# Deep-layer attention scores: mask seeding of the two score banks reworked into 64-row tile products, with the mask tables extended to match

A Trainium2 kernel in raw Bass, reviewed for correctness before it was run.

## The reference

~~~python
import numpy as np
import jax
import jax.numpy as jnp
def _softmax(x, axis=-1):
    return jax.nn.softmax(x, axis=axis)
def _gelu(x):
    return jax.nn.gelu(x, approximate=True)
def _silu(x):
    return jax.nn.silu(x)
def _sigmoid(x):
    return jax.nn.sigmoid(x)
def _layernorm(x, axis=-1, eps=1e-05):
    m = jnp.mean(x, axis=axis, keepdims=True)
    v = jnp.var(x, axis=axis, keepdims=True)
    return (x - m) / jnp.sqrt(v + eps)
def _scatter_add(tgt, idx, src, axis=0):
    return tgt.at[idx].add(src)
def _segment_sum(src, seg, n):
    return jax.ops.segment_sum(src, seg, n)
kernel_name = 'mk_seq_preln_d1_jaxref_r8_d6c5cf'
def setup_inputs(seed: int=0):
    np.random.seed(seed)
    _w = jnp.asarray
    def _L0_attn_setup():
        import jax, jax.numpy as jnp
        import numpy as np
        DIM = 128
        NUM_HEADS = 16
        HEAD_DIM = DIM // NUM_HEADS
        SCALE = HEAD_DIM ** (-0.5)
        WINDOW = 32
        EXT = WINDOW // 2
        B, N = (4, 512)
        def _local_attention(x, w_qkv, b_qkv, w_proj, b_proj):
            b, n, c = x.shape
            h, hd, w, e = (NUM_HEADS, HEAD_DIM, WINDOW, EXT)
            g = n // w
            kw_len = w + 2 * e
            qkv = (x @ w_qkv.T + b_qkv).reshape(b, n, 3, h, hd).transpose(2, 0, 3, 1, 4)
            q, k, v = (qkv[0], qkv[1], qkv[2])
            qw = q.reshape(b, h, g, w, hd)
            kp = jnp.pad(k, ((0, 0), (0, 0), (e, e), (0, 0)))
            vp = jnp.pad(v, ((0, 0), (0, 0), (e, e), (0, 0)))
            idx = jnp.arange(g)[:, None] * w + jnp.arange(kw_len)[None, :]
            kw = kp[:, :, idx]
            vw = vp[:, :, idx]
            dots = jnp.einsum('bhgqd,bhgkd->bhgqk', qw, kw) * SCALE
            pos = idx - e
            valid = (pos >= 0) & (pos < n)
            dots = jnp.where(valid[None, None, :, None, :], dots, -jnp.inf)
            attn = jax.nn.softmax(dots, axis=-1)
            out = jnp.einsum('bhgqk,bhgkd->bhgqd', attn, vw)
            out = out.reshape(b, h, n, hd).transpose(0, 2, 1, 3).reshape(b, n, c)
            return out @ w_proj.T + b_proj
        key = jax.random.key(seed)
        ks = jax.random.split(key, 5)
        x = jax.random.normal(ks[0], (B, N, DIM), dtype=jnp.float32)
        w_qkv = jax.random.normal(ks[1], (3 * DIM, DIM), dtype=jnp.float32) * 0.02
        b_qkv = jnp.zeros((3 * DIM,), dtype=jnp.float32)
        w_proj = jax.random.normal(ks[2], (DIM, DIM), dtype=jnp.float32) * 0.02
        b_proj = jnp.zeros((DIM,), dtype=jnp.float32)
        return {'x': x, 'w_qkv': w_qkv, 'b_qkv': b_qkv, 'w_proj': w_proj, 'b_proj': b_proj}
    _L0_attn_in = _L0_attn_setup()
    def _L0_ffn_setup():
        import jax, jax.numpy as jnp
        import numpy as np
        DIM = 128
        DEPTH = 6
        HEADS = 16
        DIM_HEAD = 64
        WINDOW = 32
        INNER = HEADS * DIM_HEAD
        DIM_INNER = int(DIM * 4 * 2 / 3)
        QK_SCALE = 8.0
        def shift_tokens(t):
            a, s = jnp.split(t, 2, -1)
            s = jnp.pad(s, ((0, 0), (1, 0), (0, 0)))[:, :-1]
            return jnp.concatenate([a, s], -1)
        def l2norm(t):
            return t / jnp.maximum(jnp.linalg.norm(t, axis=-1, keepdims=True), 1e-12)
        def rotate_half(x):
            x1, x2 = jnp.split(x, 2, -1)
            return jnp.concatenate([-x2, x1], -1)
        def rotary_tables(n):
            half = jnp.arange(0, DIM_HEAD, 2, dtype=jnp.float32)
            inv_freq = 1.0 / 10000.0 ** (half / DIM_HEAD)
            t = jnp.arange(n, dtype=jnp.float32)
            freqs = t[:, None] * inv_freq[None, :]
            freqs = jnp.concatenate([freqs, freqs], -1)
            base_scale = (half + 0.4 * DIM_HEAD) / (1.4 * DIM_HEAD)
            power = (t - n // 2) / (WINDOW // 2)
            scale = base_scale[None, :] ** power[:, None]
            scale = jnp.concatenate([scale, scale], -1)
            return (freqs, scale)
        def local_attention(q, k, v):
            b, h, n, d = q.shape
            w = WINDOW
            nw = n // w
            bq = q.reshape(b, h, nw, w, d)
            bk = k.reshape(b, h, nw, w, d)
            bv = v.reshape(b, h, nw, w, d)
            def look(t):
                p = jnp.pad(t, ((0, 0), (0, 0), (1, 0), (0, 0), (0, 0)))
                return jnp.concatenate([p[:, :, :nw], p[:, :, 1:]], axis=3)
            bk2, bv2 = (look(bk), look(bv))
            seq = jnp.arange(n).reshape(nw, w)
            seq_p = jnp.pad(seq, ((1, 0), (0, 0)), constant_values=-1)
            jt = jnp.concatenate([seq_p[:nw], seq_p[1:]], axis=1)
            it = seq[:, :, None]
            jb = jt[:, None, :]
            mask = (it < jb) | (it > jb + w) | (jb == -1)
            sim = jnp.einsum('bhwie,bhwje->bhwij', bq, bk2) * QK_SCALE
            sim = jnp.where(mask, -jnp.finfo(sim.dtype).max, sim)
            attn = jax.nn.softmax(sim, -1)
            out = jnp.einsum('bhwij,bhwje->bhwie', attn, bv2)
            return out.reshape(b, h, n, d)
        def attn_layer(x, Wqkv, qs, ksc, Wo):
            b, n, _ = x.shape
            qkv = x @ Wqkv
            q, k, v = jnp.split(qkv, 3, -1)
            sh = lambda t: t.reshape(b, n, HEADS, DIM_HEAD).transpose(0, 2, 1, 3)
            q, k, v = (sh(q), sh(k), sh(v))
            q = l2norm(q) * qs
            k = l2norm(k) * ksc
            freqs, scale = rotary_tables(n)
            cos, sin = (jnp.cos(freqs), jnp.sin(freqs))
            q = q * cos * scale + rotate_half(q) * sin * scale
            inv = 1.0 / scale
            k = k * cos * inv + rotate_half(k) * sin * inv
            out = local_attention(q, k, v)
            out = out.transpose(0, 2, 1, 3).reshape(b, n, INNER)
            return out @ Wo
        def ffn_layer(x, g, bln, W1, b1, W2, b2):
            mu = x.mean(-1, keepdims=True)
            var = ((x - mu) ** 2).mean(-1, keepdims=True)
            xn = (x - mu) / jnp.sqrt(var + 1e-05) * g + bln
            hg = xn @ W1 + b1
            a, gate = jnp.split(hg, 2, -1)
            return a * jax.nn.gelu(gate, approximate=False) @ W2 + b2
        key = jax.random.key(seed)
        ks = jax.random.split(key, 8)
        B, N = (2, 256)
        init = lambda k, shape: jax.random.normal(k, shape, jnp.float32) * 0.02
        return {'x': jax.random.normal(ks[0], (B, N, DIM), jnp.float32), 'Wqkv': init(ks[1], (DEPTH, DIM, 3 * INNER)), 'q_scale': jnp.ones((DEPTH, DIM_HEAD), jnp.float32), 'k_scale': jnp.ones((DEPTH, DIM_HEAD), jnp.float32), 'Wo': init(ks[2], (DEPTH, INNER, DIM)), 'ln_g': jnp.ones((DEPTH, DIM), jnp.float32), 'ln_b': jnp.zeros((DEPTH, DIM), jnp.float32), 'W1': init(ks[3], (DEPTH, DIM, 2 * DIM_INNER)), 'b1': jnp.zeros((DEPTH, 2 * DIM_INNER), jnp.float32), 'W2': init(ks[4], (DEPTH, DIM_INNER, DIM)), 'b2': jnp.zeros((DEPTH, DIM), jnp.float32)}
    _L0_ffn_in = _L0_ffn_setup()
    _d = {'L0_attn_x': _L0_attn_in['x'], 'L0_attn_w_qkv': _L0_attn_in['w_qkv'], 'L0_attn_b_qkv': _L0_attn_in['b_qkv'], 'L0_attn_w_proj': _L0_attn_in['w_proj'], 'L0_attn_b_proj': _L0_attn_in['b_proj'], 'L0_ffn_Wqkv': _L0_ffn_in['Wqkv'], 'L0_ffn_q_scale': _L0_ffn_in['q_scale'], 'L0_ffn_k_scale': _L0_ffn_in['k_scale'], 'L0_ffn_Wo': _L0_ffn_in['Wo'], 'L0_ffn_ln_g': _L0_ffn_in['ln_g'], 'L0_ffn_ln_b': _L0_ffn_in['ln_b'], 'L0_ffn_W1': _L0_ffn_in['W1'], 'L0_ffn_b1': _L0_ffn_in['b1'], 'L0_ffn_W2': _L0_ffn_in['W2'], 'L0_ffn_b2': _L0_ffn_in['b2']}
    _x0 = _d['L0_attn_x']
    _d['L0_attn_x'] = jax.random.normal(jax.random.fold_in(jax.random.key(seed), 1), (16, 256, 128), dtype=_x0.dtype)
    del _x0
    return _d
def reference(L0_attn_x, L0_attn_w_qkv, L0_attn_b_qkv, L0_attn_w_proj, L0_attn_b_proj, L0_ffn_Wqkv, L0_ffn_q_scale, L0_ffn_k_scale, L0_ffn_Wo, L0_ffn_ln_g, L0_ffn_ln_b, L0_ffn_W1, L0_ffn_b1, L0_ffn_W2, L0_ffn_b2):
    def _L0_attn_ref(x, w_qkv, b_qkv, w_proj, b_proj):
        import jax, jax.numpy as jnp
        import numpy as np
        DIM = 128
        NUM_HEADS = 16
        HEAD_DIM = DIM // NUM_HEADS
        SCALE = HEAD_DIM ** (-0.5)
        WINDOW = 32
        EXT = WINDOW // 2
        B, N = (4, 512)
        def _local_attention(x, w_qkv, b_qkv, w_proj, b_proj):
            b, n, c = x.shape
            h, hd, w, e = (NUM_HEADS, HEAD_DIM, WINDOW, EXT)
            g = n // w
            kw_len = w + 2 * e
            qkv = (x @ w_qkv.T + b_qkv).reshape(b, n, 3, h, hd).transpose(2, 0, 3, 1, 4)
            q, k, v = (qkv[0], qkv[1], qkv[2])
            qw = q.reshape(b, h, g, w, hd)
            kp = jnp.pad(k, ((0, 0), (0, 0), (e, e), (0, 0)))
            vp = jnp.pad(v, ((0, 0), (0, 0), (e, e), (0, 0)))
            idx = jnp.arange(g)[:, None] * w + jnp.arange(kw_len)[None, :]
            kw = kp[:, :, idx]
            vw = vp[:, :, idx]
            dots = jnp.einsum('bhgqd,bhgkd->bhgqk', qw, kw) * SCALE
            pos = idx - e
            valid = (pos >= 0) & (pos < n)
            dots = jnp.where(valid[None, None, :, None, :], dots, -jnp.inf)
            attn = jax.nn.softmax(dots, axis=-1)
            out = jnp.einsum('bhgqk,bhgkd->bhgqd', attn, vw)
            out = out.reshape(b, h, n, hd).transpose(0, 2, 1, 3).reshape(b, n, c)
            return out @ w_proj.T + b_proj
        return _local_attention(x, w_qkv, b_qkv, w_proj, b_proj)
    def _L0_ffn_ref(x, Wqkv, q_scale, k_scale, Wo, ln_g, ln_b, W1, b1, W2, b2):
        import jax, jax.numpy as jnp
        import numpy as np
        DIM = 128
        DEPTH = 6
        HEADS = 16
        DIM_HEAD = 64
        WINDOW = 32
        INNER = HEADS * DIM_HEAD
        DIM_INNER = int(DIM * 4 * 2 / 3)
        QK_SCALE = 8.0
        def shift_tokens(t):
            a, s = jnp.split(t, 2, -1)
            s = jnp.pad(s, ((0, 0), (1, 0), (0, 0)))[:, :-1]
            return jnp.concatenate([a, s], -1)
        def l2norm(t):
            return t / jnp.maximum(jnp.linalg.norm(t, axis=-1, keepdims=True), 1e-12)
        def rotate_half(x):
            x1, x2 = jnp.split(x, 2, -1)
            return jnp.concatenate([-x2, x1], -1)
        def rotary_tables(n):
            half = jnp.arange(0, DIM_HEAD, 2, dtype=jnp.float32)
            inv_freq = 1.0 / 10000.0 ** (half / DIM_HEAD)
            t = jnp.arange(n, dtype=jnp.float32)
            freqs = t[:, None] * inv_freq[None, :]
            freqs = jnp.concatenate([freqs, freqs], -1)
            base_scale = (half + 0.4 * DIM_HEAD) / (1.4 * DIM_HEAD)
            power = (t - n // 2) / (WINDOW // 2)
            scale = base_scale[None, :] ** power[:, None]
            scale = jnp.concatenate([scale, scale], -1)
            return (freqs, scale)
        def local_attention(q, k, v):
            b, h, n, d = q.shape
            w = WINDOW
            nw = n // w
            bq = q.reshape(b, h, nw, w, d)
            bk = k.reshape(b, h, nw, w, d)
            bv = v.reshape(b, h, nw, w, d)
            def look(t):
                p = jnp.pad(t, ((0, 0), (0, 0), (1, 0), (0, 0), (0, 0)))
                return jnp.concatenate([p[:, :, :nw], p[:, :, 1:]], axis=3)
            bk2, bv2 = (look(bk), look(bv))
            seq = jnp.arange(n).reshape(nw, w)
            seq_p = jnp.pad(seq, ((1, 0), (0, 0)), constant_values=-1)
            jt = jnp.concatenate([seq_p[:nw], seq_p[1:]], axis=1)
            it = seq[:, :, None]
            jb = jt[:, None, :]
            mask = (it < jb) | (it > jb + w) | (jb == -1)
            sim = jnp.einsum('bhwie,bhwje->bhwij', bq, bk2) * QK_SCALE
            sim = jnp.where(mask, -jnp.finfo(sim.dtype).max, sim)
            attn = jax.nn.softmax(sim, -1)
            out = jnp.einsum('bhwij,bhwje->bhwie', attn, bv2)
            return out.reshape(b, h, n, d)
        def attn_layer(x, Wqkv, qs, ksc, Wo):
            b, n, _ = x.shape
            qkv = x @ Wqkv
            q, k, v = jnp.split(qkv, 3, -1)
            sh = lambda t: t.reshape(b, n, HEADS, DIM_HEAD).transpose(0, 2, 1, 3)
            q, k, v = (sh(q), sh(k), sh(v))
            q = l2norm(q) * qs
            k = l2norm(k) * ksc
            freqs, scale = rotary_tables(n)
            cos, sin = (jnp.cos(freqs), jnp.sin(freqs))
            q = q * cos * scale + rotate_half(q) * sin * scale
            inv = 1.0 / scale
            k = k * cos * inv + rotate_half(k) * sin * inv
            out = local_attention(q, k, v)
            out = out.transpose(0, 2, 1, 3).reshape(b, n, INNER)
            return out @ Wo
        def ffn_layer(x, g, bln, W1, b1, W2, b2):
            mu = x.mean(-1, keepdims=True)
            var = ((x - mu) ** 2).mean(-1, keepdims=True)
            xn = (x - mu) / jnp.sqrt(var + 1e-05) * g + bln
            hg = xn @ W1 + b1
            a, gate = jnp.split(hg, 2, -1)
            return a * jax.nn.gelu(gate, approximate=False) @ W2 + b2
        for i in range(DEPTH):
            x = attn_layer(shift_tokens(x), Wqkv[i], q_scale[i], k_scale[i], Wo[i]) + x
            x = ffn_layer(shift_tokens(x), ln_g[i], ln_b[i], W1[i], b1[i], W2[i], b2[i]) + x
        return x
    x = L0_attn_x
    x = x + _L0_attn_ref(_layernorm(x, axis=-1), L0_attn_w_qkv, L0_attn_b_qkv, L0_attn_w_proj, L0_attn_b_proj)
    x = x + _L0_ffn_ref(_layernorm(x, axis=-1), L0_ffn_Wqkv, L0_ffn_q_scale, L0_ffn_k_scale, L0_ffn_Wo, L0_ffn_ln_g, L0_ffn_ln_b, L0_ffn_W1, L0_ffn_b1, L0_ffn_W2, L0_ffn_b2)
    return x
_drawn_inputs = setup_inputs
def setup_inputs(seed=0):
    import zlib
    import numpy as np
    out = dict(_drawn_inputs(seed))
    spreads = {'L0_attn_b_qkv': (0.0, 0.312),
     'L0_attn_b_proj': (0.0, 0.1),
     'L0_ffn_q_scale': (1.0, 0.6),
     'L0_ffn_k_scale': (1.0, 0.6),
     'L0_ffn_ln_g': (1.0, 0.6),
     'L0_ffn_ln_b': (0.0, 0.8),
     'L0_ffn_b1': (0.0, 0.8),
     'L0_ffn_b2': (0.0, 0.1)}
    factors = {'L0_attn_w_qkv': 8.0, 'L0_ffn_W1': 3.643, 'L0_ffn_W2': 3.567}
    for name, (base, spread) in spreads.items():
        noise = np.random.default_rng([zlib.crc32(name.encode()), seed]).standard_normal(out[name].shape)
        drawn = base * np.exp(spread * noise) if base else spread * noise
        out[name] = jnp.asarray(drawn.astype(out[name].dtype))
    for name, factor in factors.items():
        out[name] = (out[name] * factor).astype(out[name].dtype)
    return out
~~~

## The kernel before

This version passed the check below.

Parts that the change does not touch are left out, as marked.

~~~python
from contextlib import ExitStack
import numpy as np
import concourse.bass as bass
from concourse import mybir
ALU = mybir.AluOpType
ACT = mybir.ActivationFunctionType
F32 = mybir.dt.float32
BF16 = mybir.dt.bfloat16
I32 = mybir.dt.int32
AX_X = mybir.AxisListType.X
P = 128
SEQS, N_TOK, DIM = 16, 256, 128
TOKENS = SEQS * N_TOK
DEPTH = 6
HEADS, DIM_HEAD = 16, 64
INNER = HEADS * DIM_HEAD
DIM_INNER = int(DIM * 4 * 2 / 3)
HEAD_DIM0 = DIM // HEADS
SCALE0 = HEAD_DIM0 ** -0.5
QK_SCALE = 8.0
WINDOW = 32
BLOCK_Q = 64
BLOCK_K = BLOCK_Q + WINDOW
BLOCKS = N_TOK // BLOCK_Q
PADDED = N_TOK + WINDOW
QUADS = 8
UNIT = 512
UNITS = TOKENS // UNIT
LN_EPS = 1e-5
RSQRT_MAGIC = 1597463007.0
NEWTON_OPS = 11
PLACED = (48, 32)
PV_EXTRA = 6
FIRST_N = 2
F_CHUNKS = [(c * P, min(P, DIM_INNER - c * P)) for c in range(-(-DIM_INNER // P))]
NF = len(F_CHUNKS)
PAIRS = 4
WORK_BANKS = 3
WORK_RING = (
# ... lines 40 to 44 left out
PE_REACH = (-3, 2)
ACT_REACH = (-3, 2)
DVE_REACH = (-6, 2)
POOL_REACH = (-1, 2)
SP_REACH = (1, 1)
INSTANCES = DEPTH * SEQS
NORM_LAG = 3
STAGE = 512
STAGE_PIECES = 3 * INNER // STAGE
STAGE_FROM, SPLIT_FROM, LATE_AT, OUTER_AT = 0, 2, 11, 4
FIRST_STEPS = [
# ... lines 56 to 58 left out
STEPS = QUADS
EXP_LAG, PT_LAG, PV_LAG = 1, 2, 3
PROJECT_STEP = 3
INPUT_STEP = 4
DRAIN = PROJECT_STEP + 1
# ... lines 64 to 97 left out
class AttentionSems:
    def __init__(self, ctx, nc, tag):
        def sem(name):
            return ctx.enter_context(nc.semaphore(f"{tag}_{name}"))
# ... lines 102 to 104 left out
        self.work_free = sem("work_free")
        self.scores = sem("scores")
        self.row_max = sem("row_max")
        self.neg_max = sem("neg_max")
# ... lines 109 to 117 left out
def pe_credit(e, g, s):
    e.sem_inc(s.work_full, FIRST_N * g.items)
    e.sem_inc(s.scores, FIRST_N * 8)
    e.sem_inc(s.pt_full, FIRST_N * 8)
    e.sem_inc(s.pv_full, FIRST_N * 8)
# ... lines 123 to 137 left out
def pe_item(e, g, s, b, item, c, nxt):
# ... lines 139 to 146 left out
    if kind in ("Q", "K"):
        col = 0 if kind == "Q" else DIM
        tok = slice(g.lead, g.lead + N_TOK)
        mm = e.matmul(bank[:, 0:N_TOK], b.w0[:, col:col + P], b.x0[:, nxt, tok], start=True, stop=True)
    else:
        tok = slice(BLOCK_Q * u, BLOCK_Q * u + BLOCK_K)
        mm = e.matmul(bank[0:BLOCK_K, 0:DIM], b.x0[:, nxt, tok], b.w0[:, 2 * DIM:3 * DIM], start=True, stop=True)
    mm.then_inc(s.work_full, 1)
def pe_scores(e, g, s, b, m, c, par):
    t, row, rows, heads = quad_heads(g, m)
    bank = b.scores[m % 2]
    e.wait_ge(s.exps, c[8] + m - 1)
    if m == 0:
        e.wait_ge(s.work_read, c[g.acts] + g.acts)
    mask = b.maskb[:, t, :].unsqueeze(1).broadcast_to([P, 4, BLOCK_K])
    e.matmul(bank[:, 0:4 * BLOCK_K].rearrange("p (h k) -> p h k", h=4), b.identb[:, :], mask,
             start=True, stop=False, skip_group_check=True)
    r = slice(row, row + rows)
    for j, (slot, _) in enumerate(heads):
        for k in range(2):
            blk = 2 * t + k
            qs = slice(P * t + BLOCK_Q * k, P * t + BLOCK_Q * (k + 1))
            ks = slice(BLOCK_Q * blk, BLOCK_Q * blk + BLOCK_K)
            out = bank[64 * k:64 * k + 64, BLOCK_K * j:BLOCK_K * (j + 1)]
            last = e.matmul(out, b.q0[r, par, slot, qs], b.k0[r, par, ks], start=False, stop=j == 3, skip_group_check=True)
    last.then_inc(s.scores, 1)
def pe_transpose_probs(e, g, s, b, m, c):
    e.wait_ge(s.probs, c[8] + m + 1)
# ... lines 175 to 180 left out
def pe_values(e, g, s, b, m, c, par):
# ... lines 182 to 189 left out
    for k in range(2):
        for j in range(4):
            for quad, t, row, rows, heads in pair:
                slot, h = heads[j]
                blk = 2 * t + k
# ... lines 195 to 256 left out
def act_exp(e, g, s, b, m, c, par):
    t, row, rows, heads = quad_heads(g, m)
    e.wait_ge(s.neg_max, c[8] + m + 1)
    e.wait_ge(s.pt_full, c[8] + m - 3)
    for j, (_, h) in enumerate(heads):
        op = e.activation(b.probs[:, m % 4, j, :], b.scores[m % 2][:, BLOCK_K * j:BLOCK_K * (j + 1)], ACT.Exp,
                          bias=b.nmax0[:, m % 2, j:j + 1], scale=SCALE0, accum_out=b.den0[:, m % 4, j:j + 1])
    op.then_inc(s.exps, 1)
# ... lines 265 to 312 left out
def dve_max(e, g, s, b, m, c, par):
    t, row, rows, heads = quad_heads(g, m)
    e.wait_ge(s.scores, c[8] + m + 1)
    e.tensor_reduce(b.rmax[:, m % 2, :], b.scores[m % 2][:, 0:4 * BLOCK_K].rearrange("p (h k) -> p h k", h=4),
                    AX_X, ALU.max).then_inc(s.row_max, 1)
    e.wait_ge(s.row_max, c[8] + m + 1)
# ... lines 319 to 344 left out
def pool_normalise(e, g, s, b, m, c):
    e.wait_ge(s.recip, c[8] + m + 1)
    p = b.probs[:, m % 4, :, :]
    e.tensor_tensor(p, p, b.rden0[:, m % 4, :].unsqueeze(2).broadcast_to([P, 4, BLOCK_K]), ALU.mult).then_inc(s.probs, 1)
def pool_slot(e, g, s, b, n, prev, cur):
    c, cp, _ = counts(e, n, (8,))
# ... lines 351 to 373 left out
class DeepSems:
    def __init__(self, ctx, nc):
        def sem(name):
            return ctx.enter_context(nc.semaphore(f"deep_{name}"))
# ... lines 378 to 390 left out
        self.scaled = sem("scaled")
        self.scores = sem("scores")
        self.neg_max = sem("neg_max")
        self.shifted = sem("shifted")
# ... lines 395 to 429 left out
def pe_deep_credit(e, s):
    e.sem_inc(s.pj_full, FIRST_N * 8)
    e.sem_inc(s.t_full, FIRST_N * 8)
    e.sem_inc(s.v_full, FIRST_N * 4)
    e.sem_inc(s.scores, FIRST_N * PAIRS)
    e.sem_inc(s.shifted, FIRST_N * PAIRS)
    e.sem_inc(s.pt_full, FIRST_N * PAIRS)
# ... lines 437 to 476 left out
DEEP_PERS = (1, 2, NF, 4, 8, NEWTON_OPS) + PLACED
# ... lines 478 to 502 left out
                e.wait_ge(s.pj_free, c[8] + (u + 1))
            elif user == "t":
                e.wait_ge(s.t_copied, c[8] + (u + 1))
            elif user == "v":
                e.wait_ge(s.v_copied, c[4] + (u + 1))
            elif user == "out":
                e.wait_ge(s.residual, c[1] + 1)
            elif user == "mu":
                e.wait_ge(s.ff_var_kept, c[1] + 1)
            elif user == "rb":
                e.wait_ge(s.ff_normed, c[1] + 1)
            elif user == "up":
                e.wait_ge(s.ff_gated, c[NF] + (u + 1))
            else:
                e.wait_ge(s.ff_residual, c[1] + 1)
            return
def work_bank(b, kind, i):
    return b.work[ring_place(kind, i) % WORK_BANKS]
def three_products(e, out, x_parts, w_parts):
    (xh, xl), (wh, wl) = x_parts, w_parts
    e.matmul(out, xh, wh, start=True, stop=False)
    e.matmul(out, xh, wl, start=False, stop=False)
    return e.matmul(out, xl, wh, start=False, stop=True)
def pe_project_in(e, s, b, at, ahead, u):
    k = at(ahead)
    if not k.ok:
        return
    pe_wait_bank(e, s, at, "pj", u)
    t, isq, half = u // 4, (u // 2) % 2, u % 2
    tok = slice(WINDOW + P * t, WINDOW + P * (t + 1))
    col = (0 if isq else INNER) + 512 * half
    w = slice(col, col + 512)
    if u == 0:
        e.wait_ge(s.x_lo, k.c[2] + 2)
        if k.opens:
            e.wait_ge(s.att_ready, k.layer + 1)
    three_products(e, work_bank(b, "pj", u)[:, :], (b.xh[:, k.par, tok], b.xl[:, k.par, tok]),
                   (b.wh[k.layer % 2][:, w], b.wl[k.layer % 2][:, w])).then_inc(s.pj_full, 1)
def pe_values_in(e, s, b, at, ahead, i):
    k = at(ahead)
    if not k.ok:
        return
    pe_wait_bank(e, s, at, "v", i)
    t, half = divmod(i, 2)
    tok = slice(WINDOW + P * t, WINDOW + P * (t + 1))
    col = 2 * INNER + 512 * half
    w = slice(col, col + 512)
    if i == 0:
        e.wait_ge(s.x_lo, k.c[2] + 2)
        if k.opens:
            e.wait_ge(s.att_ready, k.layer + 1)
    three_products(e, work_bank(b, "v", i)[:, :], (b.xh[:, k.par, tok], b.xl[:, k.par, tok]),
                   (b.wh[k.layer % 2][:, w], b.wl[k.layer % 2][:, w])).then_inc(s.v_full, 1)
def pe_transpose(e, s, b, at, ahead, u):
    k = at(ahead)
    if not k.ok:
        return
    pe_wait_bank(e, s, at, "t", u)
    e.wait_ge(s.scaled, k.c[8] + (u + 1))
    for q in range(4):
        mm = e.transpose(work_bank(b, "t", u)[:, P * q:P * (q + 1)], b.rot[:, u, P * q:P * (q + 1)], b.ident[:, :])
    mm.then_inc(s.t_full, 1)
def pe_scores_of(e, s, b, at, ahead, p):
    k = at(ahead)
    if not k.ok:
        return
    t, half = divmod(p, 2)
    e.wait_ge(s.exps, k.c[4] + p)
    if half == 0:
        e.wait_ge(s.t_copied, k.c[8] + (4 * t + 4))
    mask = b.maskb[:, 2 + t, :].unsqueeze(1).broadcast_to([P, 4, BLOCK_K])
    for parity in range(2):
        e.matmul(b.scores[parity][:, 0:4 * BLOCK_K].rearrange("p (h k) -> p h k", h=4), b.identb[:, :], mask,
                 start=True, stop=False, skip_group_check=True)
    for j in range(4):
        for blk_half, parity in ((0, 0), (1, 1), (0, 1), (1, 0)):
            r = slice(64 * parity, 64 * parity + 64)
            blk, slot = 2 * t + blk_half, 4 * half + j
            mm = e.matmul(b.scores[parity][64 * blk_half:64 * blk_half + 64, BLOCK_K * j:BLOCK_K * (j + 1)],
                          b.q[r, slot, BLOCK_Q * blk:BLOCK_Q * (blk + 1)],
                          b.k[r, k.par, slot, BLOCK_Q * blk:BLOCK_Q * blk + BLOCK_K], start=False, stop=False,
                          skip_group_check=True)
    mm.then_inc(s.scores, 1)
def pe_shift(e, s, b, at, ahead, p):
    k = at(ahead)
    if not k.ok:
        return
    e.wait_ge(s.neg_max, k.c[4] + (p + 1))
    for parity in range(2):
        shift = b.nmax[:, p % 2, 4 * parity:4 * parity + 4].unsqueeze(2).broadcast_to([P, 4, BLOCK_K])
        mm = e.matmul(b.scores[parity][:, 0:4 * BLOCK_K].rearrange("p (h k) -> p h k", h=4), b.identb[:, :], shift,
                      start=False, stop=True, skip_group_check=True)
    mm.then_inc(s.shifted, 1)
def pe_transpose_probs_of(e, s, b, at, ahead, p):
    k = at(ahead)
    if not k.ok:
        return
    e.wait_ge(s.probs, k.c[4] + (p + 1))
    e.wait_ge(s.pt_copied, k.c[4] + p)
    for parity in range(2):
        for j in range(4):
            mm = e.transpose(b.pt[parity][0:BLOCK_K, P * j:P * (j + 1)], b.deep_probs[:, p % 2, 4 * parity + j, :], b.ident[:, :])
    mm.then_inc(s.pt_full, 1)
def pe_values_of(e, s, b, at, ahead, p):
    k = at(ahead)
    if not k.ok:
        return
    t, half = divmod(p, 2)
    e.wait_ge(s.pt_copied, k.c[4] + (p + 1))
    e.wait_ge(s.out_copied, k.c[4] + p)
    if half == 0:
        e.wait_ge(s.v_placed[t], k.c[PLACED[t]] + PLACED[t])
    for j in range(4):
        for blk_half in range(2):
            for parity in range(2):
                h, r = 8 * half + 2 * j + parity, slice(64 * parity, 64 * parity + 64)
                col = P * j + BLOCK_Q * blk_half
                mm = e.matmul(b.out[r, col:col + BLOCK_Q], b.v[:, k.par, 2 * t + blk_half, DIM_HEAD * h:DIM_HEAD * (h + 1)],
                              b.deep_ptf[:, p % 2, 512 * parity + col:512 * parity + col + BLOCK_Q], start=True, stop=True)
    mm.then_inc(s.pv_full, 1)
def pe_project_out(e, s, b, at, ahead):
    k = at(ahead)
    if not k.ok:
        return
    pe_wait_bank(e, s, at, "out", 0)
    e.wait_ge(s.out_copied, k.c[4] + PAIRS)
    if k.opens:
        e.wait_ge(s.wo_loaded, 16 * (k.layer + 1))
    out = work_bank(b, "out", 0)[:, 0:N_TOK]
    for chunk in range(INNER // P):
        mm = e.matmul(out, b.wo[k.layer % 2][:, chunk, :], b.ot8[:, chunk, :], start=chunk == 0, stop=chunk == INNER // P - 1)
    mm.then_inc(s.proj_full, 1)
def act_input_of(e, s, b, at, ahead):
    k = at(ahead)
    if not k.ok:
        return
    e.wait_ge(s.pj_full, k.c[8] - 8)
    e.wait_ge(s.v_full, k.c[4] - 4)
    if k.layer > 0:
        e.wait_ge(s.ff_residual, k.c[1] - SEQS + 1)
    e.activation(b.xh[0:64, k.par, WINDOW:PADDED], b.X[0:64, bass.ds(k.seq * N_TOK, N_TOK)], ACT.Copy).then_inc(s.x_hi, 1)
    e.activation(b.xh[64:P, k.par, WINDOW + 1:PADDED], b.X[64:P, bass.ds(k.seq * N_TOK, N_TOK - 1)], ACT.Copy).then_inc(s.x_hi, 1)
def act_square(e, s, b, at, ahead, u):
# ... lines 646 to 651 left out
def act_copy_t(e, s, b, at, ahead, u):
# ... lines 653 to 657 left out
    if isq and half == 0:
        e.wait_ge(s.scores, k.c[4] + (2 * t + 2 - PAIRS))
    if u == 0:
        e.wait_ge(s.scores, k.c[4] - PAIRS)
    src = work_bank(b, "t", u)[:, :].rearrange("p (h t) -> p h t", h=4)
    slots = slice(4 * half, 4 * half + 4)
    if isq:
        dst = b.q[:, slots, P * t:P * (t + 1)]
# ... lines 666 to 710 left out
def dve_rope(e, s, b, at, ahead, u):
# ... lines 712 to 717 left out
    pj = work_bank(b, "pj", u)[:, :].rearrange("p (h s d) -> p h s d", h=8, s=2)
    cos = table[:, t, first, :].rearrange("p (s d) -> p s d", s=2).unsqueeze(1).broadcast_to([P, 8, 2, 32])
    sin = table[:, t, first + 1, :].rearrange("p (s d) -> p s d", s=2).unsqueeze(1).broadcast_to([P, 8, 2, 32])
    e.wait_ge(s.sq_summed, k.c[8] + (u + 1))
    e.wait_ge(s.rotated, k.c[8] + (u - 1))
# ... lines 723 to 742 left out
def dve_max_of(e, s, b, at, ahead, p):
    k = at(ahead)
    if not k.ok:
        return
    e.wait_ge(s.scores, k.c[4] + (p + 1))
    e.wait_ge(s.shifted, k.c[4] + (p - 1))
    e.tensor_reduce(b.nmax[:, p % 2, :].rearrange("p (b h) -> p b h", b=2),
# ... lines 750 to 766 left out
def pool_input_of(e, s, b, at, ahead):
    k = at(ahead)
    if not k.ok:
        return
    for i, (r, d) in enumerate([(slice(0, 64), 0), (slice(64, P), 1)]):
        e.wait_ge(s.x_hi, k.c[2] + (i + 1))
        if i == 1:
# ... lines 774 to 784 left out
def pool_scale(e, s, b, at, ahead, u):
# ... lines 786 to 791 left out
    col = 2 * HEADS * t + HEADS * isq + 8 * half
    r = b.rs[:, col:col + 8].unsqueeze(2).broadcast_to([P, 8, DIM_HEAD])
    v = b.rot[:, u, :].rearrange("p (h d) -> p h d", h=8)
    e.tensor_tensor(v, v, r, ALU.mult).then_inc(s.scaled, 1)
def pool_normalise_of(e, s, b, at, ahead, p):
# ... lines 797 to 800 left out
    probs = b.deep_probs[:, p % 2, :, :]
    e.tensor_tensor(probs, probs, b.rden[:, p % 2, :].unsqueeze(2).broadcast_to([P, 8, BLOCK_K]), ALU.mult).then_inc(s.probs, 1)
def sp_place_values(e, s, b, at, ahead):
    k = at(ahead)
# ... lines 805 to 831 left out
def pe_ff_rstd(e, s, b, at, ahead):
# ... lines 833 to 837 left out
    for t in range(2):
        col = 4 * HEADS + t
        mm = e.matmul(work_bank(b, "rb", 0)[:, P * t:P * (t + 1)], b.rs[:, col:col + 1].broadcast_to([P, P]), b.ident[:, :],
                      start=True, stop=True)
    mm.then_inc(s.ff_rstd, 1)
# ... lines 843 to 929 left out
def dve_ff_residual(e, s, b, at, ahead):
# ... lines 931 to 933 left out
    e.wait_ge(s.ff_down, k.c[1] + 1)
    cols = slice(k.seq * N_TOK, (k.seq + 1) * N_TOK)
    x = b.X[:, cols]
    e.scalar_tensor_tensor(x, work_bank(b, "dn", 0)[:, 0:N_TOK], b.vecs[:, k.layer, 8:9], x, ALU.add, ALU.add).then_inc(s.ff_residual, 1)
def dve_outer(e, s, b, at, ahead):
# ... lines 939 to 942 left out
    if k.opens:
        e.wait_ge(s.outer_loaded, 16)
    cols = slice(k.seq * N_TOK, (k.seq + 1) * N_TOK)
    e.tensor_tensor(b.outer[:, cols], b.outer[:, cols], b.X[:, cols], ALU.add).then_inc(s.summed, 1)
def sp_stage_attention(e, s, b, layer, i):
# ... lines 948 to 954 left out
def pool_split_attention(e, s, b, layer, i):
# ... lines 956 to 965 left out
    if i == STAGE_PIECES - 1:
        e.wait_ge(s.scales_loaded, 16 * (layer + 1))
        e.wait_ge(s.att_split, number + 1)
        e.tensor_tensor(b.table[layer % 2], b.rope, b.qks_sb[:, :, :].unsqueeze(1).broadcast_to([P, 2, 4, DIM_HEAD]),
                        ALU.mult).then_inc(s.att_ready, 1)
def sp_late_weights(e, s, b, layer):
# ... lines 972 to 1152 left out
class NormSems:
    def __init__(self, ctx, nc, tag):
        def sem(name):
            return ctx.enter_context(nc.semaphore(f"{tag}_{name}"))
# ... lines 1157 to 1185 left out
            for t in range(4):
                v = 4 * (u - 1) + t
                mm = e.matmul(variances(b, 0 if u - 1 < UNITS // 2 else 1)[:, v:v + 1], b.sqc[:, (u - 1) % 2, P * t:P * (t + 1)], b.inv_dim[:, 0:1],
                              start=True, stop=True)
            mm.then_inc(s.variance, 1)
def variances(b, half):
    return b.bank[5 + half]
def stats_dve(e, s, b, base, base_newton, dst):
    for u in range(UNITS):
        e.wait_ge(s.mean, base + u + 1)
        if u == 0:
            e.wait_ge(s.normed, base + 0)
        e.tensor_tensor(unit(b.xc, u), unit(b.X1, u), b.bank[u % 2][:, :], ALU.subtract).then_inc(s.centred, 1)
        if u >= UNITS - 3:
            for i in range(4):
                rstd_dve(e, s, b, base, base_newton, 0, 4 * (u - UNITS + 3) + i)
    norm_dve_diag(e, s, b, base, base_newton + NEWTON_OPS + 1, 0, 0)
    norm_dve_diag(e, s, b, base + 1, base_newton + NEWTON_OPS + 1, 1, 1)
    norm_dve(e, s, b, base, 0, 0, dst)
    for i in range(NEWTON_OPS + 1):
        rstd_dve(e, s, b, base, base_newton, 1, i)
def rstd_dve(e, s, b, base, base_newton, half, i):
    cols = slice(2 * UNITS * half, 2 * UNITS * (half + 1))
    e.wait_ge(s.newton, base_newton + (NEWTON_OPS + 1) * half + i)
    if i == 0:
        e.wait_ge(s.variance, base + UNITS // 2 * (half + 1))
        e.tensor_scalar(b.var[:, cols], variances(b, half)[:, cols], LN_EPS, None, ALU.add).then_inc(s.newton, 1)
    else:
        rsqrt_op(e, i - 1, b.nx[:, cols], b.rstd[:, cols], b.na[:, cols], b.var[:, cols], 0.0, 1.0).then_inc(s.newton, 1)
def norm_dve_diag(e, s, b, base, base_newton, u, par):
    e.wait_ge(s.newton, base_newton)
    e.wait_ge(s.rstd, base - 1)
    e.tensor_tensor(b.diag[:, par, :, :], b.ident[:, :].unsqueeze(1).broadcast_to([P, 4, P]),
                    b.rstd[:, bass.ds(u * 4, 4)].unsqueeze(2).broadcast_to([P, 4, P]), ALU.mult).then_inc(s.diag, 1)
def norm_pe(e, s, b, base, par):
    e.wait_ge(s.diag, base + 1)
    e.wait_ge(s.normed, base - 1)
    e.matmul(b.bank[7 * par][:, :], b.ones[:, :], b.diag[:, par, :, :].rearrange("p a b -> p (a b)"), start=True, stop=True).then_inc(s.rstd, 1)
def norm_dve(e, s, b, base, u, par, dst):
    e.wait_ge(s.rstd, base + 1)
    e.tensor_tensor(unit(dst, u), unit(b.xc, u), b.bank[7 * par][:, :], ALU.mult).then_inc(s.normed, 1)
def build(nc, x_t, w0, wo0, vec0, vbias, masks, ident, inv_dim, ones, rope, rowmask, wqkv, qks, wo, w1, w2, vecs, out_t):
    with ExitStack() as ctx:
        def sb(name, shape, dt=F32):
            return ctx.enter_context(nc.sbuf_tensor(name, shape, dt))
        def sem(name):
            return ctx.enter_context(nc.semaphore(name))
        b = Buffers()
        banks = {i: ctx.enter_context(nc.psum_tensor(f"bank{i}", [P, 512], F32)) for i in (0, 1, 2, 7)}
        score_pair = ctx.enter_context(nc.psum_tensor("bank34", [P, 1024], F32))
        b.pt_pair = ctx.enter_context(nc.psum_tensor("bank56", [P, 1024], F32))
        for i, pair_of in ((3, score_pair), (5, b.pt_pair)):
            banks[i], banks[i + 1] = pair_of[:, 0:512], pair_of[:, 512:1024]
        b.bank = [banks[i] for i in range(8)]
        b.work, b.scores, b.pt, b.out = b.bank[0:3], b.bank[3:5], b.bank[5:7], b.bank[7]
        b.score_pair = score_pair[:, :].rearrange("p (b c) -> p b c", b=2)[:, :, 0:4 * BLOCK_K]
        b.X = sb("x_stream", [P, TOKENS])
        wpair = [sb(f"weights_{k}", [P, 4 * INNER]) for k in range(2)]
        b.wh = [w[:, 0:3 * INNER // 2].bitcast(BF16) for w in wpair]
        b.wl = [w[:, 3 * INNER // 2:3 * INNER].bitcast(BF16) for w in wpair]
        b.wo = [w[:, 3 * INNER:4 * INNER].rearrange("p (c d) -> p c d", c=INNER // P) for w in wpair]
        b.outer, b.X1 = wpair[0], wpair[1]
        b.stage = sb("stage", [P, 2, STAGE])
        wffn = [sb(f"wffn_{k}", [P, 2 * DIM_INNER + NF * DIM]) for k in range(2)]
        b.w1 = [w[:, 0:2 * DIM_INNER] for w in wffn]
        b.w2 = [w[:, 2 * DIM_INNER:].rearrange("p (c d) -> p c d", c=NF) for w in wffn]
        w0_sb = sb("w_first", [P, 4 * DIM])
        b.w0, b.wo0 = w0_sb[:, 0:3 * DIM], w0_sb[:, 3 * DIM:]
        b.ident, b.inv_dim, b.ones = sb("ident", [P, P]), sb("inv_dim", [P, P]), sb("ones", [P, P])
        b.identb = sb("identb", [P, P], BF16)
        maskf = wffn[0][:, 0:5 * BLOCK_K].rearrange("p (m k) -> p m k", m=5)
        b.maskb = sb("maskb", [P, 5, BLOCK_K], BF16)
        rope_sb = sb("rope", [P, 2, 4, DIM_HEAD])
        b.rope = rope_sb[:, :, :, :]
        b.qks_sb = sb("qks", [P, 4, DIM_HEAD])
        b.table = [sb(f"table_{k}", [P, 2, 4, DIM_HEAD])[:, :, :, :] for k in range(2)]
        b.rowmask = sb("rowmask", [P, 4])
        b.qkb = sb("bias0", [P, 3])
        b.vbias = sb("vbias0", [BLOCK_K, DIM])
        b.vecs = sb("vecs", [P, DEPTH, 9])
        qbuf = sb("qbuf", [P, 8 * N_TOK])
        kbuf = sb("kbuf", [P, 2 * 8 * PADDED])
        vbuf = sb("vbuf", [P, 2 * BLOCKS * INNER])
        b.q = qbuf[:, :].rearrange("p (s t) -> p s t", s=8)
        b.k = kbuf[:, :].rearrange("p (a s t) -> p a s t", a=2, s=8)
        b.v = vbuf[0:BLOCK_K, :].rearrange("p (a s t) -> p a s t", a=2, s=BLOCKS)
        b.q0 = qbuf[:, 0:2 * 4 * N_TOK].rearrange("p (a s t) -> p a s t", a=2, s=4)
        b.k0 = kbuf[:, 0:2 * PADDED].rearrange("p (a t) -> p a t", a=2)
        rotbuf = sb("rotbuf", [P, 8 * 512])
        b.rot = rotbuf[:, :].rearrange("p (s d) -> p s d", s=8)
        mbuf = sb("mbuf", [P, 4 * 512])
        m4 = mbuf[:, :].rearrange("p (k s d) -> p k s d", k=2, s=2)
        b.m1, b.m2 = m4[:, 0], m4[:, 1]
        b.sq = sb("sq", [P, 2, 512])
        b.ss, b.rs = sb("ss", [P, 4 * HEADS + 2]), sb("rs", [P, 4 * HEADS + 2])
        b.nx, b.na = sb("newton_x", [P, 4 * HEADS + 2]), sb("newton_a", [P, 4 * HEADS + 2])
        b.rmax, b.nmax0 = sb("rmax", [P, 2, 4]), sb("nmax0", [P, 2, 4])
        b.nmax = sb("nmax", [P, 2, 8], BF16)
        b.den0, b.rden0 = sb("den0", [P, 4, 4]), sb("rden0", [P, 4, 4])
        b.den, b.rden = sb("den", [P, 2, 8]), sb("rden", [P, 2, 8])
        b.probs = sb("probs", [P, 4, 4, BLOCK_K])
        b.deep_probs = b.probs[:, :, :, :].rearrange("p (a c) h k -> p a (c h) k", a=2)
        b.ptf = sb("probs_t", [BLOCK_K, 4, 512])
        b.deep_ptf = b.ptf[:, :, :].rearrange("p (a c) t -> p a (c t)", a=2)
        b.vstage = sb("v_stage", [P, 2, INNER])
        otbuf = sb("outs_t", [P, 8 * N_TOK])
        b.ot8 = otbuf[:, :].rearrange("p (c t) -> p c t", c=8)
        b.ot = otbuf[:, 0:N_TOK]
        xbuf = sb("inputs", [P, 2 * PADDED])
        b.xh, b.xl = (xbuf[:, PADDED * k:PADDED * (k + 1)].bitcast(BF16).rearrange("p (a t) -> p a t", a=2)
                      for k in range(2))
        b.x0 = xbuf[:, :].rearrange("p (a t) -> p a t", a=2)
        b.qbias = sb("qbias0", [P, 4])
        def pair(a, at, n=2):
            return a[:, at:at + n * UNIT].rearrange("p (s t) -> p s t", s=n)
        b.xc = vbuf[:, 0:TOKENS]
        b.sqc = pair(qbuf, 2 * UNIT)
        b.diag = pair(mbuf, 2 * UNIT).rearrange("p s (a t) -> p s a t", a=4)
        b.ff_xs = sb("ff_xs", [P, N_TOK])
        b.ff_xc, b.ff_xn, b.ff_ge = (sb(f"ff_{n}", [P, 2, N_TOK]) for n in ("xc", "xn", "ge"))
        b.ff_h, b.ff_sq = sb("ff_h", [P, NF, N_TOK]), sb("ff_sq", [P, N_TOK])
        b.var, b.rstd = sb("var", [P, 4 * UNITS]), sb("rstd", [P, 4 * UNITS])
        g0 = Geometry()
        loaded = sem("loaded")
        s1 = DeepSems(ctx, nc)
        b.wqkv, b.qks, b.wo_in, b.w1_in, b.w2_in, b.out_t = wqkv, qks, wo, w1, w2, out_t
        loads = [(b.X1[:, :], x_t), (b.ident[:, :], ident), (b.inv_dim[:, :], inv_dim), (b.ones[:, :], ones),
                 (maskf[:, :, :], masks), (rope_sb[:, :, :, :], rope), (b.rowmask[:, :], rowmask), (b.qkb[:, :], vec0),
                 (b.vbias[:, :], vbias), (b.vecs[:, :, :], vecs), (b.w0, w0), (b.wo0, wo0)]
        with nc.Block() as block:
            @block.sync
            def _(sp):
                for dst, src in loads:
                    sp.dma_start(dst, src).then_inc(loaded, 16)
            @block.gpsimd
            def _(pool):
                pool.memset(kbuf[:, :], 0.0)
                pool.memset(xbuf[:, :], 0.0)
            @block.vector
            def _(dve):
                dve.wait_ge(loaded, 16 * len(loads))
                dve.tensor_copy(b.identb[:, :], b.ident[:, :])
                dve.tensor_copy(b.maskb[:, :, :], maskf)
                dve.tensor_tensor(b.qbias[:, :], b.rowmask[:, :], b.qkb[:, 0:1].broadcast_to([P, 4]), ALU.mult)
        def layer_norm(tag, with_split):
            s = NormSems(ctx, nc, tag)
# ... lines 1332 to 1353 left out
                    def _(pool):
                        pool.memset(kbuf[:, :], 0.0)
                        pool.memset(xbuf[:, :], 0.0)
                        pool.memset(b.ff_xs[:, :], 0.0)
                        pool.memset(b.ss[:, :], 1.0)
                        for i in range(STAGE_PIECES):
                            pool_split_attention(pool, s1, b, 0, i)
                @block.vector
                def _(dve):
                    dve_norm_credit(dve, s)
                    ready = 2 * (2 * (NEWTON_OPS + 1))
                    stats_dve(dve, s, b, UNITS, ready // 2, b.X)
                    for u in range(1, UNITS):
                        if u + 1 < UNITS:
                            norm_dve_diag(dve, s, b, UNITS + u + 1, ready, u + 1, (u + 1) % 2)
                        norm_dve(dve, s, b, UNITS + u, u, u % 2, b.X)
        layer_norm("ln0", False)
        with nc.Block() as block:
            @block.vector
            def _(dve):
                dve.memset(vbuf[:, :], 0.0)
        s0 = AttentionSems(ctx, nc, "first")
        with nc.Block() as block:
            @block.tensor
            def _(pe):
                pe_credit(pe, g0, s0)
                pe_attention(pe, g0, s0, b, FIRST_N)
            @block.scalar
            def _(act):
                act_credit(act, g0, s0)
                act_attention(act, g0, s0, b, FIRST_N)
            @block.vector
            def _(dve):
                dve_credit(dve, g0, s0)
                dve_attention(dve, g0, s0, b, FIRST_N)
            @block.gpsimd
            def _(pool):
                pool_credit(pool, g0, s0)
                pool_attention(pool, g0, s0, b, FIRST_N)
        layer_norm("ln1", True)
        with nc.Block() as block:
            @block.sync
            def _(sp):
                sp_deep_credit(sp, s1)
                sp.wait_ge(s1.outer_stored, 16)
                sp_deep_layers(sp, s1, b)
                for q in range(SEQS):
                    sp.wait_ge(s1.summed, q + 1)
                    sp.dma_start(out_t[:, N_TOK * q:N_TOK * (q + 1)], b.outer[:, N_TOK * q:N_TOK * (q + 1)]).then_inc(s1.stored, 16)
                sp.wait_ge(s1.stored, 16 * SEQS)
            @block.tensor
            def _(pe):
                pe_deep_credit(pe, s1)
                pe_deep_layers(pe, s1, b)
            @block.scalar
            def _(act):
                act_deep_credit(act, s1)
                act_deep_layers(act, s1, b)
            @block.vector
            def _(dve):
                dve_deep_credit(dve, s1)
                dve_deep_layers(dve, s1, b)
            @block.gpsimd
            def _(pool):
                pool_deep_credit(pool, s1)
                pool_deep_layers(pool, s1, b)
def constants():
    f = np.float32
    big = -1e30
    q, k = np.arange(BLOCK_Q)[:, None], np.arange(BLOCK_K)[None, :]
    masks = np.zeros((P, 5, BLOCK_K), f)
    for t in range(2):
        for half in range(2):
            blk = 2 * t + half
            rows = slice(64 * half, 64 * half + 64)
            pos = 64 * blk + k - 16
            lo = 32 * (q // 32)
            ok = (k >= lo) & (k < lo + 64) & (pos >= 0) & (pos < N_TOK)
            masks[rows, t] = np.where(ok, 0.0, big)
            i, j = 64 * blk + q, 64 * blk + k - 32
            same = (j // 32 == i // 32) | (j // 32 == i // 32 - 1)
            ok = same & (j >= 0) & (i >= j) & (i <= j + 32)
            masks[rows, 2 + t] = np.where(ok, 0.0, big)
    half = np.arange(0, DIM_HEAD, 2, dtype=f)
    inv_freq = (f(1.0) / f(10000.0) ** (half / f(DIM_HEAD))).astype(f)
    t = np.arange(N_TOK, dtype=f)
    freqs = t[:, None] * inv_freq[None, :]
    base = ((half + f(0.4 * DIM_HEAD)) / f(1.4 * DIM_HEAD)).astype(f)
    power = (t - N_TOK // 2) / f(WINDOW // 2)
    scale = (base[None, :].astype(np.float64) ** power[:, None]).astype(f)
    cos, sin = np.cos(freqs.astype(np.float64)), np.sin(freqs.astype(np.float64))
    tabs = []
    for sc in (scale.astype(np.float64) * QK_SCALE, 1.0 / scale.astype(np.float64)):
        tabs.append(np.concatenate([cos * sc, cos * sc], 1))
        tabs.append(np.concatenate([-sin * sc, sin * sc], 1))
    rope = np.stack(tabs, 1).astype(f).reshape(2, P, 4, DIM_HEAD).transpose(1, 0, 2, 3)
    rowmask = (np.arange(P)[:, None] % 32 // HEAD_DIM0 == np.arange(4)[None, :]).astype(f)
    return masks, np.eye(P, dtype=f), np.full((P, P), 1.0 / DIM, f), np.ones((P, P), f), rope, rowmask
def kernel(L0_attn_x, L0_attn_w_qkv, L0_attn_b_qkv, L0_attn_w_proj, L0_attn_b_proj, L0_ffn_Wqkv,
           L0_ffn_q_scale, L0_ffn_k_scale, L0_ffn_Wo, L0_ffn_ln_g, L0_ffn_ln_b, L0_ffn_W1, L0_ffn_b1,
           L0_ffn_W2, L0_ffn_b2):
    import concourse.bacc as bacc
    from concourse.bass_utils import run_bass_kernel_spmd
    def arr(a):
        return np.ascontiguousarray(np.asarray(a))
    masks, ident, inv_dim, ones, rope, rowmask = constants()
    x = arr(L0_attn_x)
    bq = arr(L0_attn_b_qkv)
    qs, ks = arr(L0_ffn_q_scale), arr(L0_ffn_k_scale)
    swap = np.roll(np.arange(DIM_HEAD), DIM_HEAD // 2)
    qks = np.stack([qs, qs[:, swap], ks, ks[:, swap]], 1)[:, None]
    b1 = arr(L0_ffn_b1)
    b1p = np.zeros((DEPTH, 2, NF * P), b1.dtype)
    b1p[:, :, :DIM_INNER] = b1.reshape(DEPTH, 2, DIM_INNER)
    w2 = arr(L0_ffn_W2)
    w2p = np.zeros((DEPTH, NF * P, DIM), w2.dtype)
    w2p[:, :DIM_INNER] = w2
    vecs = np.concatenate([arr(L0_ffn_ln_g)[:, None], arr(L0_ffn_ln_b)[:, None],
                           b1p.reshape(DEPTH, 2 * NF, P), arr(L0_ffn_b2)[:, None]], 1)
    arrays = {
        "x_t": x.reshape(TOKENS, DIM).T, "w0": arr(L0_attn_w_qkv).T, "wo0": arr(L0_attn_w_proj).T,
        "vec0": np.stack([bq[:DIM], bq[DIM:2 * DIM], arr(L0_attn_b_proj)], 1),
        "vbias": np.broadcast_to(bq[2 * DIM:], (BLOCK_K, DIM)), "masks": masks, "ident": ident,
        "inv_dim": inv_dim, "ones": ones, "rope": rope, "rowmask": rowmask, "wqkv": arr(L0_ffn_Wqkv),
        "qks": np.broadcast_to(qks, (DEPTH, P, 4, DIM_HEAD)), "wo": arr(L0_ffn_Wo), "w1": arr(L0_ffn_W1),
        "w2": w2p, "vecs": vecs.transpose(2, 0, 1),
    }
    arrays = {k: np.ascontiguousarray(v) for k, v in arrays.items()}
    nc = bacc.Bacc("TRN2", target_bir_lowering=False, num_devices=1)
    args = {k: nc.dram_tensor(f"in_{k}", v.shape, mybir.dt.from_np(v.dtype), kind="ExternalInput").ap()
            for k, v in arrays.items()}
    out = nc.dram_tensor("out_t", (DIM, TOKENS), F32, kind="ExternalOutput").ap()
    build(nc, **args, out_t=out)
    r = run_bass_kernel_spmd(nc, [{f"in_{k}": v for k, v in arrays.items()}], core_ids=[0])
    return r.results[0]["out_t"].T.reshape(x.shape)
~~~

## The change

Each deep-layer score step seeds two PSUM banks with the additive window mask before the query-key products accumulate onto it. The old code used two full-array identity products, one per bank. The new code uses four 64×64 identity products, each on its own tile of the PE array, so that they can overlap and take about half the array time. For the second bank the mask halves come from the opposite partition half, so two half-swapped mask tables are added to the constants.

~~~diff
--- before.py
+++ after.py
@@ -569,11 +569,13 @@
     t, half = divmod(p, 2)
     e.wait_ge(s.exps, k.c[4] + p)
     if half == 0:
         e.wait_ge(s.t_copied, k.c[8] + (4 * t + 4))
-    mask = b.maskb[:, 2 + t, :].unsqueeze(1).broadcast_to([P, 4, BLOCK_K])
-    for parity in range(2):
-        e.matmul(b.scores[parity][:, 0:4 * BLOCK_K].rearrange("p (h k) -> p h k", h=4), b.identb[:, :], mask,
+    for blk_half, parity in ((0, 0), (1, 1), (0, 1), (1, 0)):
+        half_of = (blk_half + parity) % 2
+        r, c = slice(64 * half_of, 64 * half_of + 64), slice(64 * blk_half, 64 * blk_half + 64)
+        mask = b.maskb[r, 2 + 2 * parity + t, :].unsqueeze(1).broadcast_to([64, 4, BLOCK_K])
+        e.matmul(b.scores[parity][c, 0:4 * BLOCK_K].rearrange("p (h k) -> p h k", h=4), b.identb[r, r], mask,
                  start=True, stop=False, skip_group_check=True)
     for j in range(4):
         for blk_half, parity in ((0, 0), (1, 1), (0, 1), (1, 0)):
             r = slice(64 * parity, 64 * parity + 64)
@@ -1252,10 +1254,10 @@
         w0_sb = sb("w_first", [P, 4 * DIM])
         b.w0, b.wo0 = w0_sb[:, 0:3 * DIM], w0_sb[:, 3 * DIM:]
         b.ident, b.inv_dim, b.ones = sb("ident", [P, P]), sb("inv_dim", [P, P]), sb("ones", [P, P])
         b.identb = sb("identb", [P, P], BF16)
-        maskf = wffn[0][:, 0:5 * BLOCK_K].rearrange("p (m k) -> p m k", m=5)
-        b.maskb = sb("maskb", [P, 5, BLOCK_K], BF16)
+        maskf = wffn[0][:, 0:6 * BLOCK_K].rearrange("p (m k) -> p m k", m=6)
+        b.maskb = sb("maskb", [P, 6, BLOCK_K], BF16)
         rope_sb = sb("rope", [P, 2, 4, DIM_HEAD])
         b.rope = rope_sb[:, :, :, :]
         b.qks_sb = sb("qks", [P, 4, DIM_HEAD])
         b.table = [sb(f"table_{k}", [P, 2, 4, DIM_HEAD])[:, :, :, :] for k in range(2)]
@@ -1420,9 +1422,9 @@
 def constants():
     f = np.float32
     big = -1e30
     q, k = np.arange(BLOCK_Q)[:, None], np.arange(BLOCK_K)[None, :]
-    masks = np.zeros((P, 5, BLOCK_K), f)
+    masks = np.zeros((P, 6, BLOCK_K), f)
     for t in range(2):
         for half in range(2):
             blk = 2 * t + half
             rows = slice(64 * half, 64 * half + 64)
@@ -1433,8 +1435,9 @@
             i, j = 64 * blk + q, 64 * blk + k - 32
             same = (j // 32 == i // 32) | (j // 32 == i // 32 - 1)
             ok = same & (j >= 0) & (i >= j) & (i <= j + 32)
             masks[rows, 2 + t] = np.where(ok, 0.0, big)
+            masks[64 - 64 * half:128 - 64 * half, 4 + t] = masks[rows, 2 + t]
     half = np.arange(0, DIM_HEAD, 2, dtype=f)
     inv_freq = (f(1.0) / f(10000.0) ** (half / f(DIM_HEAD))).astype(f)
     t = np.arange(N_TOK, dtype=f)
     freqs = t[:, None] * inv_freq[None, :]
~~~

## The check

The check is the build for the chip, then a run in the instruction-level simulator with its race detector on. The run must end, and the outputs must be finite and agree with the reference within bounds. The ways it can end:

A. it passes
B. a data race: two accesses to the same memory (SBUF, PSUM or DRAM) that nothing orders, a PSUM bank conflict among them
C. a semaphore race: a wait that different increments can meet, or an increment or clear that is not ordered with a wait and can change what the wait sees
D. deadlock or hang: instructions wait on each other for ever, whether the build finds the cycle, the simulator stops, or the run times out
E. NaN or inf turns up in an output or on the way
F. wrong values: finite, but they differ from the reference by more than the check allows
G. a read of memory that was never written or still holds another tile's data, or an access out of bounds
H. the build refuses the kernel: no space, an operand or instruction that the hardware rules do not allow, or a check of the builder such as low-precision accumulation
I. the chip stops the program with an error

## The review, before the run

**Values and indices.** For parity 0, `half_of` equals `blk_half`, so slot `2+t` is read from its own rows. For parity 1, `half_of` is `1-blk_half` and the slot is `4+t`. `masks[64 - 64 * half:128 - 64 * half, 4 + t] = masks[rows, 2 + t]` puts block `half` on exactly those rows. `b.identb[r, r]` is a 64×64 identity, so each product copies the right mask. Operands are [64,64] and [64,4,96], and the output is 64 partitions by 384 columns. Safe.

**Table size.** `maskf` grows to 576 of the 1066 columns of `wffn[0]`. The DMA, the view and `maskb` all become six deep. `maskb` grows by 192 bytes per partition. The listed tensors come to about 208.5 kB against roughly 213 kB usable, so it fits. Old slot 4 was all zero, and no visible line reads it. A reader in the omitted lines would now see a mask, which is unlikely.

**Written-bits.** Each bank gets two `start=True` products, on partitions 0–63 and 64–127. Each clears only its own two quadrants and covers all 384 columns. The later `start=False` products accumulate onto the mask. No mask product clears another's bits, and no unwritten column is read. Safe.

**Other engines.** `e.wait_ge(s.exps, k.c[4] + p)` still precedes every write to the banks. `mm.then_inc(s.scores, 1)` still sits on the last score product, and products complete in program order. No semaphore count changes, so neither deadlock nor semaphore race follows.

**PE tiles against PSUM banks (least trusted).** Write (row half, column half) → bank, partitions:
- mask 1: (0,0) → bank 0, 0–63
- mask 2: (0,1) → bank 1, 64–127
- mask 3: (1,0) → bank 1, 0–63
- mask 4: (1,1) → bank 0, 64–127
- score 1: (0,0) → bank 0, 0–63
- score 2: (1,1) → bank 1, 64–127
- score 3: (1,0) → bank 1, 0–63
- score 4: (0,1) → bank 0, 64–127

The score products use row half = parity = bank, so a bank only ever sees one row tile. The old masks used all 128 rows, so they overlapped every tile and could not run beside a score product. The new masks break that pairing.

Masks 1 and 4 write bank 0 from different row tiles at once, and masks 2 and 3 do the same in bank 1. Those partitions are disjoint. Score 2, however, accumulates from row half 1 onto bytes that mask 2 wrote from row half 0. Score 4 does the same from row half 0 over mask 4. Both pairs share bank and quadrants, share the 64×64 tiling mode, and have no wait between them.

The Trainium skill's PSUM page says that different row tiles may not access one bank at the same time and that software must synchronise them. It reports a collision error when they meet in one bank × quadrant.

The mitigating argument is tile occupancy. Score 2 reuses the tile of mask 4, which started after mask 2 and has the same 384 columns. So mask 2 should have streamed out before score 2 starts, and score 4 starts after score 2. That is an argument from timing and start order, with no semaphore behind it. A checker that treats distinct row tiles as concurrent would report these pairs. One that applies the rule to the whole bank would report masks 1 and 4 already.

Choosing `half_of = parity`, with the swapped slot when `blk_half != parity`, would use the same four tiles and keep one row tile per bank.

**Numerics.** Bf16 masks of -1e30 or 0 times 1 give the same values as before, so nothing new can become NaN.

Chances: A 0.43, B 0.47, C 0.01, D 0.01, E 0.01, F 0.03, G 0.01, H 0.02, I 0.01.

Forecast: B

## The result

The version failed with a data race.

~~~text
PsumBankConflict: PSUM bank conflict (core 0): PE WRITE(bank34) and the earlier PE WRITE(bank34) both use PSUM bank 5, partitions 64-95, and nothing orders them: the earlier instruction is PE instruction #2975 and engine PE is only synchronized with PE instructions through #2963. PSUM collision: two Tensor Engine matmuls from different row tiles (stationary operands at SBUF partitions 0 and 64, tiling mode 64x64) write the same PSUM bank quadrant (partitions 64-127 and 64-127) without ordering. The PE array runs different row tiles of one tiling mode concurrently; on trn2 this is NRT error 1004 (PSUM_COLLISION) at 4 or more fp32 columns per matmul and silently wrong sums at 1-2 columns. Order the two with a semaphore wait, or put them on different banks. (neuron-cc's scheduler fences such pairs, in a pass concourse does not run; Tile serializes the accesses to each PSUM bank.)
Prior Instruction I-4277 :  PE Matmult out=[dt.float32@bank34_set+66048:[[1024, 64], [1, 384]]] in=[dt.bfloat16@maskb_set+384:[[576, 64], [0, 4], [1, 96]], dt.bfloat16@identb_set:[[128, 64], [1, 64]]] start_tensor_calc=True stop_tensor_calc=False tile_size=(64, 64) tile_position=(0, 64) 
Current Instruction I-4281 :  PE Matmult out=[dt.float32@bank34_set+66048:[[1024, 64], [1, 96]]] in=[dt.float32@kbuf_set+294976:[[4608, 64], [1, 96]], dt.float32@qbuf_set+131136:[[2048, 64], [1, 64]]] start_tensor_calc=False stop_tensor_calc=False tile_size=(64, 64) tile_position=(64, 64) 
~~~

## The repair

A later version passed the same check. Against the failing version:

~~~diff
--- before.py
+++ after.py
@@ -565,21 +565,21 @@
 def pe_scores_of(e, s, b, at, ahead, p):
     k = at(ahead)
     if not k.ok:
         return
     t, half = divmod(p, 2)
     e.wait_ge(s.exps, k.c[4] + p)
     if half == 0:
         e.wait_ge(s.t_copied, k.c[8] + (4 * t + 4))
     for blk_half, parity in ((0, 0), (1, 1), (0, 1), (1, 0)):
-        half_of = (blk_half + parity) % 2
-        r, c = slice(64 * half_of, 64 * half_of + 64), slice(64 * blk_half, 64 * blk_half + 64)
-        mask = b.maskb[r, 2 + 2 * parity + t, :].unsqueeze(1).broadcast_to([64, 4, BLOCK_K])
+        r, c = slice(64 * parity, 64 * parity + 64), slice(64 * blk_half, 64 * blk_half + 64)
+        kind = 2 if blk_half == parity else 4
+        mask = b.maskb[r, kind + t, :].unsqueeze(1).broadcast_to([64, 4, BLOCK_K])
         e.matmul(b.scores[parity][c, 0:4 * BLOCK_K].rearrange("p (h k) -> p h k", h=4), b.identb[r, r], mask,
                  start=True, stop=False, skip_group_check=True)
     for j in range(4):
         for blk_half, parity in ((0, 0), (1, 1), (0, 1), (1, 0)):
             r = slice(64 * parity, 64 * parity + 64)
             blk, slot = 2 * t + blk_half, 4 * half + j
             mm = e.matmul(b.scores[parity][64 * blk_half:64 * blk_half + 64, BLOCK_K * j:BLOCK_K * (j + 1)],
                           b.q[r, slot, BLOCK_Q * blk:BLOCK_Q * (blk + 1)],
                           b.k[r, k.par, slot, BLOCK_Q * blk:BLOCK_Q * blk + BLOCK_K], start=False, stop=False,
~~~

## Why

**The fault.** In `pe_scores_of` the failing version picks the mask product's row tile with `half_of = (blk_half + parity) % 2`. The score products in the loop below pick theirs with `r = slice(64 * parity, 64 * parity + 64)`. The two choices agree when `blk_half` is 0 and differ when `blk_half` is 1. Where they differ, the mask and the score it seeds go to the same bank and the same 64 partitions from different row tiles of the 64×64 mode. Both are in PE's stream with no wait between them.

**The pair in the message.** The offsets identify both instructions:

- **Output:** `bank34_set+66048` is 64 × 1024 + 512. That is partition 64 in the second half of the pair, so `b.scores[1]` at `blk_half` 1.
- **I-4277:** `maskb_set+384` is partition 0, slot 4 (384 / 96). Slot `2 + 2 * parity + t` with parity 1 gives t = 0. This is the second mask product, (blk_half, parity) = (1, 1), at `tile_position=(0, 64)`.
- **I-4281:** `kbuf_set+294976` is 64 × 4608 + 64, and `qbuf_set+131136` is 64 × 2048 + 64. That is partition 64, slot 0, block 1, so t = 0, half = 0, j = 0. This is the second score product, at `tile_position=(64, 64)`.

So this is trip p = 0. The code emits two more masks and one score between the two, which matches the gap of four in the instruction numbers. The score accumulates onto the mask's first 96 columns. Bank 5 fits the order in which the PSUM tensors are allocated: four single banks, then the pair.

The fourth mask and the fourth score form the same kind of pair in `b.scores[0]`, partitions 64–127. The tool stopped before reaching it.

Masks 2 and 3 also write one bank from different row tiles, but on disjoint halves, and no report came at mask 3. The message speaks of a "PSUM bank quadrant", so the checker works per quadrant.

The old full-array masks passed this check. The message speaks of "different row tiles of one tiling mode", and a full-array product is not in the 64×64 mode.

**The repair.** The line `r, c = slice(64 * parity, 64 * parity + 64), slice(64 * blk_half, 64 * blk_half + 64)` gives each mask the row tile of the scores it seeds. Every 64×64 product of this function into `b.scores[parity]` now comes from row half `parity`. Mask and score on one region share both row and column tile.

The line `kind = 2 if blk_half == parity else 4` must change with it to keep the values right. Block `blk_half` lies on rows `64 * blk_half` in slot `2 + t`, and on the other half in slot `4 + t`. The needed rows start at `64 * parity`, so slot `4 + t` serves exactly when the two differ.

This cures the fault, because it removes the conflicting pairs and hides none of them. It adds no wait, and the four masks still use four distinct tiles. The six-deep tables and the line that fills slots 4 and 5 had nothing to do with the race and stay.

The runs do not show how the old, failing and repaired versions compare in time.

## On a chip

The Trainium skill's PSUM page reports that two TensorE writes from different row tiles of one tiling mode into one bank × quadrant raise error 1004 at four or more fp32 columns per matmul; here they have 384 and 96. Nothing shown settles whether this pair really overlaps on silicon, since the score reuses the tile of a mask issued after the conflicting one. The code holds no wait that would rule it out.

## The review in hindsight

The forecast was right, and the table of row half, column half, bank and partitions decided it. It led straight to "Score 2, however, accumulates from row half 1 onto bytes that mask 2 wrote from row half 0", which is the reported pair. The proposed `half_of = parity` with the swapped slot is the repair that later passed.

Two real flaws remain. The review gave passing 0.43 on the strength of tile occupancy and start order, having itself noted that this has "no semaphore behind it". A race detector asks what orders two accesses, so that argument deserved less weight.

It also said a whole-bank checker "would report masks 1 and 4 already". In issue order, masks 2 and 3 would come first, since they share `b.scores[1]` and mask 3 precedes mask 4.

## What to carry to other kernels

When full-array matmuls are split into PE tiles, list for every product its row tile, its column tile, its PSUM bank and its quadrants, including products that were already there. Two products from different row tiles of one tiling mode that write the same bank and quadrant need a wait or an explicit drain between them, even when one seeds the other and both are in PE's program order. One way to remove such a pair without a wait is to keep one row tile per bank, if the operands are laid out to match; accesses to that bank by other engines or in other tiling modes still have to be checked.
